# A change to a kernel

A Trainium2 kernel in raw Bass. Each change is traced through the code before it is run; then its result is given, and at the end why.

## The inputs

From the reference program:

~~~python
kernel_name = 'mk_cond_resid_d2_seqx_r2_c152d2'
~~~

The reference program's inputs, by name, type and shape:

~~~text
x: float32 [4, 1024, 1024]
fside_BxSx1_0: float32 [4, 1024, 1]
cond_2048: float32 [4, 1024]
L1_cond_W_emb: float32 [1024, 2048]
L1_cond_b_emb: float32 [2048]
L1_cond_g_norm: float32 [1024]
L1_cond_W_qkv: float32 [1024, 3072]
L1_cond_g_q: float32 [64]
L1_cond_g_k: float32 [64]
L1_cond_W_out: float32 [1024, 1024]
~~~

## The kernel

This version passes the check below. Parts that the changes do not touch are left out, as marked.

~~~python
from contextlib import ExitStack
import concourse.bass as bass
from concourse import mybir
F32 = mybir.dt.float32
F32R = mybir.dt.float32r
BF16 = mybir.dt.bfloat16
I32 = mybir.dt.int32
U8 = mybir.dt.uint8
ALU = mybir.AluOpType
ACT = mybir.ActivationFunctionType
AX = mybir.AxisListType.X
P = 128
LOWEST = -3.4028234663852886e38
SIGN = -2147483648
def wait(e, sem, value):
    if not isinstance(value, int) or value > 0:
        e.wait_ge(sem, value)
def wait_apart(e, sem, value, passed):
    e.wait_ge(sem, value)
    if not isinstance(value, int):
        e.sem_inc(passed, 1)
def cond_block(nc, x, s_in, cond, w_emb, b_emb, g_norm, w_qkv, g_q, g_k, w_out, out, ctx):
    B, N, D = x.shape
    T = N // P
    KT = D // P
    DH = g_q.shape[0]
    HEADS = D // DH
    PAIRS = HEADS // 2
    TOPK = 10240
    STEPS = 32
    UNROLL = 8
    WARM = 12
    EPS = 1e-6
    HALF = N // 2
    CHUNK = T * N // 4
    NC = B * KT
    assert T == 8 and KT == 8 and PAIRS == 8 and HALF == 512 and DH == 64
    def sem(name):
        return ctx.enter_context(nc.semaphore(name))
    def sb(name, shape, dt=F32):
        return ctx.enter_context(nc.sbuf_tensor(name, shape, dt))
    keys = sb("keys", [P, T, N])
    wh = sb("wh", [P, KT, 3, P], F32R)
    pt = sb("pt", [P, 2, N])
    stage = sb("stage", [P, 4, P], F32R)
    sq = sb("sq", [P, 4, DH])
    qkn = sb("qkn", [P, 2, 4, DH])
    otok = sb("otok", [P, T, P])
    ostg = sb("ostg", [P, N])
    trash = sb("trash", [P, CHUNK], U8)
# ... lines 51 to 71 left out
    flip2 = sb("flip2", [P, 2], I32)
    thr_f = thr.bitcast(F32)
    inner = ExitStack()
    xn = inner.enter_context(nc.sbuf_tensor("xn", [P, 2, KT, N], F32R))
    wl = inner.enter_context(nc.sbuf_tensor("wl", [P, KT, 3, P], F32R))
    v2 = inner.enter_context(nc.sbuf_tensor("v2", [P, 2, T, 2, DH + 1], F32))
    heads_t = inner.enter_context(nc.sbuf_tensor("heads_t", [DH + 1, N], F32))
    sB0 = inner.enter_context(nc.sbuf_tensor("sB0", [P, 4, N], F32R))
    sA0 = inner.enter_context(nc.sbuf_tensor("sA0", [P, 4, N], F32R))
    sB1 = inner.enter_context(nc.sbuf_tensor("sB1", [P, 4, N], F32R))
    sA1 = inner.enter_context(nc.sbuf_tensor("sA1", [P, 4, N], F32R))
    inner.close()
    sA, sB = [sA0, sA1], [sB0, sB1]
    wemb_v = sb("wemb", [P, KT, 2 * N])
    wf = sb("wf", [P, KT, 3, P])
    oTt = sb("oTt", [P, 2, KT, P])
    sb("v2_rest", [P, 2 * T * 2 * (DH + 1) - 2 * N])
    xtmp = sb("xtmp", [P, 2, HALF])
    wo = sb("wo", [P, KT, N])
    xin = sb("xin", [P, 2, N])
    xr = sb("xr", [P, 4, N])
# ... lines 93 to 96 left out
    w_full, w_high, w_low = (a[:].rearrange("p k s c -> p (k s c)") for a in (wf, wh, wl))
    tb = eqm
    mask = xr[:].rearrange("p a n -> p (a n)").bitcast(BF16)
    ones = stage[:].rearrange("p a n -> p (a n)").bitcast(BF16)[:, 0:HALF]
    mask_cuts = [0, 3072, 5632, 7168, T * N]
    cond_rows = pt[0:B, :, :]
    xres, yout = pt[:, 0, :], pt[:, 1, :]
    pst = ctx.enter_context(nc.psum_tensor("pst", [P, 4, HALF], F32))
    ppv = ctx.enter_context(nc.psum_tensor("ppv", [P, 2, HALF], F32))
    pax = ctx.enter_context(nc.psum_tensor("pax", [P, 2, HALF], F32))
    paxr = pax[:].bitcast(F32R)
    d_par, d_wemb, d_gqk, d_s, d_tb, d_w, d_wo = (
        sem(n) for n in ("d_par", "d_wemb", "d_gqk", "d_s", "d_tb", "d_w", "d_wo"))
# ... lines 110 to 115 left out
        sem(n) for n in ("c_pool", "c_cst", "c_par", "c_parT", "c_cnd", "c_rows", "c_cndT"))
    k_max, k_key, k_exp, k_diag = sem("k_max"), sem("k_key"), sem("k_exp"), sem("k_diag")
    passed = sem("passed")
    y_mask, y_sum, y_up = sem("y_mask"), sem("y_sum"), sem("y_up")
    z_init, z_cnt, z_sum, z_tot, z_up = (sem(n) for n in ("z_init", "z_cnt", "z_sum", "z_tot", "z_up"))
    f_dve, f_tri, f_x1, f_sq, f_rs, f_xr, f_xt, f_ev = (
        sem(n) for n in ("f_dve", "f_tri", "f_x1", "f_sq", "f_rs", "f_xr", "f_xt", "f_ev"))
    a_qkv, a_sq, a_v, a_ss, a_rs, a_hi, a_lo, a_tr, a_ev, a_row, a_g, a_qk = (
        sem(n) for n in ("a_qkv", "a_sq", "a_v", "a_ss", "a_rs", "a_hi", "a_lo", "a_tr", "a_ev", "a_row", "a_g", "a_qk"))
    m_s, m_mx, m_cb, m_row, m_ev = (sem(n) for n in ("m_s", "m_mx", "m_cb", "m_row", "m_ev"))
    t_st, t_ex, t_pv, t_mv, t_tk, t_rl, t_on, t_ot, t_oe = (
        sem(n) for n in ("t_st", "t_ex", "t_pv", "t_mv", "t_tk", "t_rl", "t_on", "t_ot", "t_oe"))
    o_wi, o_mm, o_add = sem("o_wi"), sem("o_mm"), sem("o_add")
    d_ost = sem("d_ost")
    d_oin = [sem(f"d_oin{t}") for t in range(2)]
    w_h, w_l, f_lo, c_one = (sem(n) for n in ("w_h", "w_l", "f_lo", "c_one"))
    oT_scr = nc.dram_tensor("oT_scr", [D, N], F32, kind="Internal").ap()
    oT_pairs = oT_scr.rearrange("(i p) n -> p i n", p=P)
    x_v = x.rearrange("b (p t) n -> b p t n", t=T)
    out_v = out.rearrange("b (p t) n -> b p t n", t=T)
    wqkv_v = w_qkv.rearrange("(k p) (s i c) -> p k s i c", p=P, s=3, i=PAIRS)
    def qkv_bank(alone, t):
        return ppv[:, 0, :] if alone and t % 2 else pax[:, 0, :]
    def max_banks(alone, j):
        return ppv if alone and (j + j // T) % 2 else pax
    def heads_of(k, t):
        return ostg[:, t * P:(t + 1) * P] if k == KT - 1 else oTt[:, t % 2, k, :]
    CST = 2
    class Sync:
        def __init__(self, e):
            self.e = e
        def setup(self):
# ... lines 148 to 153 left out
            e.dma_start(gqk[:, 0, :], g_q.partition_broadcast(P)).then_inc(d_gqk, 16)
            e.dma_start(gqk[:, 1, :], g_k.partition_broadcast(P)).then_inc(d_gqk, 16)
            e.dma_start(wemb_v[:], w_emb.rearrange("(k p) n -> p k n", p=P)).then_inc(d_wemb, 16)
            self.load_w(0)
            e.sem_inc(d_ost, 16)
        def load_keys(self, b):
            e = self.e
            for t in range(T):
                e.dma_start(keys[:, t, :], x_v[b, :, t, :]).then_inc(d_key[t], 16)
                if t == 0:
                    e.dma_start(tb[:], cond[b, :].partition_broadcast(P)).then_inc(d_tb, 16)
        def load_w(self, i):
            for s in range(3):
                self.e.dma_start(wf[:, :, s, :], wqkv_v[:, :, s, i, :]).then_inc(d_w, 16)
        def search_alone(self, b):
            pass
        def x_tile(self, b, t):
            self.e.dma_start(xin[:, t % 2, :], x_v[b, :, t, :]).then_inc(d_xin[t % 2], 16)
# ... lines 172 to 202 left out
                            self.residual(ob, t + 1, c)
                    if t + 2 < T:
                        self.heads_tile(ob, t + 2)
        def heads_tile(self, b, t):
            e = self.e
            if t > 1:
                e.wait_ge(o_mm, 2 * T * b + 2 * (t - 1))
            e.dma_start(oTt[:, t % 2, 0:KT - 1, :],
                        oT_pairs[:, 0:KT - 1, t * P:(t + 1) * P]).then_inc(d_oin[t % 2], 16)
        def residual(self, b, t, c):
            self.e.dma_start(xres[:, c * HALF:(c + 1) * HALF],
                             out_v[b, :, t, c * HALF:(c + 1) * HALF]).then_inc(d_res[c], 16)
        def prep_alone(self, b, kb):
            e = self.e
            if kb is not None:
                e.wait_ge(f_xr, T * (b + 1))
                self.load_keys(kb)
            e.wait_ge(a_qkv, T * (PAIRS * b + 1))
            self.load_w(1)
        def pair(self, b, i, par, search, prep, first):
            e, gp = self.e, PAIRS * b + i
            if not first:
                for h in range(2):
                    e.wait_ge(t_oe, 2 * (gp - 1) + h + 1)
                    e.dma_start(oT_pairs[:, i - 1, h * HALF:(h + 1) * HALF],
                                ostg[:, h * HALF:(h + 1) * HALF]).then_inc(d_ost, 16)
            if prep:
                wait_apart(e, a_qkv, T * (gp + 2), passed)
                self.load_w((i + 2) % PAIRS)
            else:
                e.wait_ge(t_pv, CST + 2 * T * gp)
                e.dma_start(wo[:], w_out.rearrange("(k p) n -> p k n", p=P)).then_inc(d_wo, 16)
        def finish(self):
            for c in range(2):
                self.e.wait_ge(d_y[c], 16 * T * B)
                self.e.wait_ge(d_x1[c], 16 * T // 2 * B)
    class Pool:
        def __init__(self, e):
            self.e = e
        def setup(self):
# ... lines 243 to 255 left out
            e.wait_ge(a_g, 1)
            for t in range(T):
                self.keys_tile(0, t)
            self.split_w(0)
        def split_w(self, n):
            e = self.e
            for c in range(3):
                cols = slice(c * N, (c + 1) * N)
                e.wait_ge(w_h, 3 * n + c + 1)
                e.tensor_tensor(w_low[:, cols], w_full[:, cols], w_high[:, cols].bitcast(F32),
                                ALU.subtract).then_inc(w_l, 1)
        def keys_tile(self, b, t):
            e, k = self.e, T * b + t
            wait_apart(e, k_key, 3 * k + 3, passed)
            e.affine_select(out=keys[:, t, :], in_=keys[:, t, :], compare_op=ALU.not_equal, fill=LOWEST,
                            base=t, pattern=[[-1, N]], channel_multiplier=T).then_inc(k_diag, 1)
            wait_apart(e, k_diag, k + 1, passed)
        def search_alone(self, b):
            pass
        def boundary(self, ob, fb):
# ... lines 276 to 278 left out
            for t in range(T):
# ... lines 280 to 284 left out
                if t % 4 == 3:
                    for k in range(KT):
                        m = 2 * KT * fb + KT * (t // 4) + k
                        cols = slice(t // 4 * HALF, (t // 4 + 1) * HALF)
                        e.wait_ge(f_ev, m + 1)
                        e.tensor_tensor(xn[:, 1, k, cols], xtmp[:, k % 2, :], xn[:, 0, k, cols].bitcast(F32),
                                        ALU.subtract).then_inc(f_lo, 1)
        def prep_tile(self, gp, t):
            e, u = self.e, T * gp + t
            cols = slice(4 * (t % 2), 4 * (t % 2) + 4)
            st, qk = stage, qkn[:, t % 2]
            wait_apart(e, a_ss, u + 1, passed)
            e.tensor_scalar(rs[:, cols], ss[:, cols], 1.0 / DH, EPS, ALU.mult, ALU.add).then_inc(a_rs, 1)
            e.wait_ge(a_rs, 4 * u + 1)
            e.tensor_tensor(rs[:, cols], rs[:, cols], half4[:], ALU.pow).then_inc(a_rs, 1)
            wait_apart(e, a_qk, u + 1, passed)
            e.wait_ge(a_rs, 4 * u + 2)
            e.tensor_tensor(qk, qk, rs[:, cols].unsqueeze(2).broadcast_to([P, 4, DH]), ALU.mult).then_inc(a_rs, 1)
            e.wait_ge(a_rs, 4 * u + 3)
            e.tensor_tensor(qk[:, 0:2, :], qk[:, 0:2, :], gain_qk[:].unsqueeze(1).broadcast_to([P, 2, DH]),
                            ALU.mult).then_inc(a_rs, 1)
            if not isinstance(u, int) or u > 0:
                wait_apart(e, a_tr, u, passed)
            wait_apart(e, a_rs, 4 * u + 4, passed)
            e.tensor_copy(st[:, 0:2, 0:DH], qk[:, 0:2, :])
            e.tensor_copy(st[:, 2:4, DH:P], qk[:, 2:4, :]).then_inc(a_hi, 1)
        def prep_rows(self, gp, par, tiles):
            e = self.e
            wait_apart(e, a_qkv, T * gp + 1, passed)
            wait_apart(e, a_hi, tiles, passed)
            wait_apart(e, w_l, 3 * (gp + 1), passed)
            e.memset(sA[par][DH:DH + 1, 0:2, :].bitcast(F32), 0.0).then_inc(a_row, 1)
            e.memset(sA[par][DH:DH + 1, 2:4, :].bitcast(F32), -1.0).then_inc(a_row, 1)
            wait_apart(e, a_row, 2 * (gp + 1), passed)
        def prep_alone(self, b, kb):
            gp = PAIRS * b
            for t in range(T):
                self.prep_tile(gp, t)
                if t == 0:
                    e = self.e
                    wait_apart(e, a_qkv, T * gp + 1, passed)
                    e.memset(v2[:, :, :, :, DH:DH + 1], 1.0).then_inc(c_one, 1)
                    wait_apart(e, c_one, b + 1, passed)
                    self.prep_rows(gp, 0, T * gp + 1)
                if kb is not None and t > 0:
                    self.keys_tile(kb, t - 1)
            if kb is not None:
                self.keys_tile(kb, T - 1)
            self.split_w(gp + 1)
        def pair(self, b, i, par, search, prep, first):
            e, gp = self.e, PAIRS * b + i
            if prep:
                self.prep_rows(gp + 1, 1 - par, T * (gp + 1))
            else:
                wait_apart(e, d_wo, 16 * (b + 1), passed)
                for k in range(KT):
                    cols = slice(k * P, (k + 1) * P)
                    w = e.tensor_tensor(wo[:, k, cols], wo[:, k, cols], ident, ALU.add)
                w.then_inc(o_wi, 1)
            for t in range(T):
                if prep:
                    self.prep_tile(gp + 1, t)
            if prep:
                self.split_w(gp + 2)
        def finish(self):
            pass
    class Scalar:
        def __init__(self, e):
            self.e = e
        def setup(self):
# ... lines 355 to 358 left out
            e.activation(carry[:], half4[:, 0:1], ACT.Copy).then_inc(t_ex, CST)
            e.wait_ge(c_par, 1)
            e.activation(paramsT[:], pax[:, 0, 0:NC + 24], ACT.Copy).then_inc(c_parT, 1)
            for c in range(3):
                self.split_w(0, c)
        def split_w(self, n, c):
            e, cols = self.e, slice(c * N, (c + 1) * N)
            e.wait_ge(d_w, 48 * (n + 1))
            e.activation(w_high[:, cols], w_full[:, cols], ACT.Copy).then_inc(w_h, 1)
        def keys_tile(self, b, t):
            e, k = self.e, T * b + t
            e.wait_ge(k_max, 2 * k + 2)
            e.activation(keys[:, t, :], keys[:, t, :], ACT.Exp, bias=knm[:, t:t + 1],
                         accum_out=kz[:, t:t + 1]).then_inc(k_exp, 1)
        def search_alone(self, b):
            pass
        def boundary(self, ob, fb):
# ... lines 376 to 379 left out
            if fb is not None:
                for g in range(2):
# ... lines 382 to 395 left out
                    for k in range(KT):
                        m = 2 * KT * fb + KT * g + k
                        wait_apart(e, f_xt, m + 1, passed)
                        e.activation(xn[:, 0, k, g * HALF:(g + 1) * HALF], ppv[:, k % 2, :], ACT.Identity,
                                     scale=gain[:, k, bass.ds(fb, 1)], bias=gain[:, KT + k, bass.ds(fb, 1)])
                        if not isinstance(m, int) or m > 1:
                            wait_apart(e, f_lo, m - 1, passed)
                        e.activation(xtmp[:, k % 2, :], ppv[:, k % 2, :], ACT.Identity,
                                     scale=gain[:, k, bass.ds(fb, 1)],
                                     bias=gain[:, KT + k, bass.ds(fb, 1)]).then_inc(f_ev, 1)
            if ob is not None:
# ... lines 407 to 413 left out
        def prep_tile(self, gp, par, t, alone=False, z=None):
            e, u = self.e, T * gp + t
            bank = qkv_bank(alone, t)
            e.wait_ge(a_qkv, u + 1)
            if z is not None:
                self.search_tot(z)
            wait(e, a_ss, u)
            e.activation(sq[:].rearrange("p h d -> p (h d)"), bank[:, 0:4 * DH], ACT.Square).then_inc(a_sq, 1)
            wait(e, a_lo, u - 1)
            e.activation(qkn[:, t % 2].rearrange("p h d -> p (h d)"), bank[:, 0:4 * DH], ACT.Copy).then_inc(a_qk, 1)
            e.activation(v2[:, par, t, :, 0:DH], bank[:, 4 * DH:6 * DH].rearrange("p (h d) -> p h d", h=2),
                         ACT.Copy).then_inc(a_v, 1)
        def stack_tile(self, gp, par, t):
            e, u = self.e, T * gp + t
            e.wait_ge(a_tr, u + 1)
            src = pax[:, 1, :].rearrange("p (h c) -> p h c", h=4)
            cols = slice(t * P, (t + 1) * P)
            e.activation(sB[par][:, :, cols], src, ACT.Copy)
            e.activation(sA[par][0:DH, 2:4, cols], src[DH:P, 2:4, :], ACT.Copy)
            e.activation(sA[par][0:DH, 0:2, cols], src[0:DH, 0:2, :], ACT.Copy).then_inc(a_ev, 1)
        def max_row(self, gp, par, hh):
            e = self.e
            e.wait_ge(m_row, 2 * gp + hh + 1)
            e.activation(sA[par][DH:DH + 1, hh, :], pax[DH:DH + 1, :, :].rearrange("p a b -> p (a b)"),
                         ACT.Copy).then_inc(m_ev, 1)
        def exp(self, gp, hh, kt):
            e, w = self.e, T * (2 * gp + hh) + kt
            e.wait_ge(t_st, w + 1)
            e.wait_ge(t_pv, CST + w - 1)
            e.activation(pt[:, kt % 2, :], pst[:, 2 * (kt % 2):2 * (kt % 2) + 2, :].rearrange("p a b -> p (a b)"),
                         ACT.Exp, scale=DH ** -0.5).then_inc(t_ex, 1)
        def out_move(self, gp, hh):
            e, g = self.e, 2 * gp + hh
            e.wait_ge(t_pv, CST + T * (g + 1))
            e.activation(heads_t[:], ppv[0:DH + 1, :, :].rearrange("p a b -> p (a b)"), ACT.Copy).then_inc(t_mv, 1)
        def out_rows(self, gp, h, stored):
            e = self.e
            wait_apart(e, t_ot, 2 * gp + h + 1, passed)
            if stored is not None:
                e.wait_ge(d_ost, 32 * stored + 16)
            e.activation(ostg[:, h * HALF:(h + 1) * HALF], pax[:, 1, :], ACT.Copy).then_inc(t_oe, 1)
        def prep_alone(self, b, kb):
            gp = PAIRS * b
            for t in range(T):
                self.prep_tile(gp, 0, t, True)
                if kb is not None:
                    self.keys_tile(kb, t)
                if t > 1:
                    self.stack_tile(gp, 0, t - 2)
            self.stack_tile(gp, 0, T - 2)
            self.stack_tile(gp, 0, T - 1)
            for c in range(3):
                self.split_w(gp + 1, c)
            self.max_row(gp, 0, 0)
        def pair(self, b, i, par, search, prep, first):
            gp = PAIRS * b + i
            self.exp(gp, 0, 0)
            self.max_row(gp, par, 1)
            for t in range(T):
                if t < T - 1:
                    self.exp(gp, 0, t + 1)
                else:
                    self.exp(gp, 1, 0)
                    self.out_move(gp, 0)
                if t == 0 and not first:
                    self.out_rows(gp - 1, 0, (PAIRS - 1) * b + i - 1)
                if prep:
                    if t > 1:
                        self.stack_tile(gp + 1, 1 - par, t - 2)
                    self.prep_tile(gp + 1, 1 - par, t, z=step_before(b, i, t) if search else None)
                elif search and t in (0, 4):
                    self.search_tot(step_before(b, i, t // 2))
                if t == 0 and not first:
                    self.out_rows(gp - 1, 1, None)
            for t in range(T):
                if t < T - 1:
                    self.exp(gp, 1, t + 1)
                if search and not prep and t in (0, 4, 7):
                    self.search_tot(STEPS * b + 4 * i + {0: 1, 4: 2, 7: 3}[t])
                if prep and t < 2:
                    self.stack_tile(gp + 1, 1 - par, T - 2 + t)
                if prep and t == T // 2:
                    self.max_row(gp + 1, 1 - par, 0)
                if prep and t in (3, 5, 6):
                    self.split_w(gp + 2, (3, 5, 6).index(t))
            self.out_move(gp, 1)
        def finish(self):
            pass
    class Vector:
        def __init__(self, e):
            self.e = e
# ... lines 505 to 673 left out
        def row_max(self, gp, j, alone=False):
# ... lines 675 to 693 left out
        def prep_alone(self, b, kb):
            gp = PAIRS * b
            for t in range(T):
                if kb is not None:
                    self.keys_first(kb, t)
                self.prep_sums(gp, t)
                if t > 0:
                    self.prep_split(gp, t - 1)
                if kb is not None and t > 0:
                    self.keys_last(kb, t - 1)
            self.prep_split(gp, T - 1)
            if kb is not None:
                self.keys_last(kb, T - 1)
            for j in range(2 * T):
                self.row_max(gp, j, True)
        def pair(self, b, i, par, search, prep, first):
            gp = PAIRS * b + i
            if search and first:
                self.search_init(b + 1)
            z = STEPS * b + 4 * i
            for t in range(T):
                before = step_before(b, i, t) if search else None
                if prep:
                    self.prep_sums(gp + 1, t)
                    if t == T - 1:
                        self.normalise(gp, 0)
                    if t > 0:
                        self.prep_split(gp + 1, t - 1)
                    if before is not None:
                        self.search_update(before)
                    if search:
                        self.search_count(z + t // 2, 2 * (t % 2))
                    if t == T - 1:
                        self.prep_split(gp + 1, t)
                    if search:
                        self.search_count(z + t // 2, 2 * (t % 2) + 1)
                else:
                    if t == T // 2:
                        self.normalise(gp, 0)
                    if before is not None:
                        self.search_update(before)
                    if search:
                        self.search_count(z + t // 2, 2 * (t % 2))
                        self.search_count(z + t // 2, 2 * (t % 2) + 1)
            if search and not prep:
                self.search_update(z + 3)
            if prep:
                for j in range(2 * T):
                    self.row_max(gp + 1, j)
            self.normalise(gp, 1)
        def finish(self):
            pass
    class Tensor:
        def __init__(self, e):
            self.e = e
# ... lines 749 to 829 left out
            i.then_inc(o_mm, 1)
        def prep_tile(self, gp, t, alone=False, z=None):
            e, u = self.e, T * gp + t
            if t == 0:
                e.wait_ge(w_l, 3 * (gp + 1))
            elif t > 1 or not alone:
                e.wait_ge(a_v, u - 1 if alone else u)
            for k in range(KT):
                for m, (a, w) in enumerate(((0, wh), (0, wl), (1, wh))):
                    i = e.matmul(qkv_bank(alone, t)[:, 0:6 * DH], xn[:, a, k, t * P:(t + 1) * P],
                                 w[:, k, :, :].rearrange("p s c -> p (s c)"), start=(k == 0 and m == 0),
                                 stop=(k == KT - 1 and m == 2))
            i.then_inc(a_qkv, 1)
            if z is not None:
                self.search_sum(z)
        def search_sum(self, z):
            e = self.e
            e.wait_ge(z_cnt, CST + 4 * z + 4)
            e.matmul(pax[:, 0, 6 * DH:6 * DH + 4], allp[:], cnt[:, 0:4], start=True, stop=True).then_inc(z_sum, 1)
        def transpose_tile(self, gp, t):
            e, u = self.e, T * gp + t
            e.wait_ge(a_lo, u + 1)
            if t > 0:
                e.wait_ge(a_ev, u)
            for h in range(4):
                i = e.transpose(paxr[:, 1, h * P:(h + 1) * P], stage[:, h, :], identr[:])
            i.then_inc(a_tr, 1)
        def score_max(self, gp, par, j, alone=False):
# ... lines 858 to 871 left out
        def max_row(self, gp, hh):
            e = self.e
            e.wait_ge(m_cb, 2 * gp + hh + 1)
            for q in range(T):
                i = e.matmul(pax[0:DH + 1, q // 4, (q % 4) * P:(q % 4 + 1) * P], mz[:, hh, q:q + DH + 1],
                             identr[:], start=True, stop=True)
            i.then_inc(m_row, 1)
        def scores(self, gp, par, hh, kt):
            e, w = self.e, T * (2 * gp + hh) + kt
            if kt == 0:
                e.wait_ge(m_ev, 2 * gp + hh + 1)
            e.wait_ge(t_ex, CST + w - 1)
            for m, (op, k) in enumerate(((sA[par], DH + 1), (sB[par], P))):
                for c in range(2):
                    i = e.matmul(pst[:, 2 * (kt % 2) + c, :], op[0:k, 2 + hh, kt * P:(kt + 1) * P],
                                 op[0:k, hh, c * HALF:(c + 1) * HALF], start=(m == 0), stop=(m == 1),
                                 skip_group_check=True)
            i.then_inc(t_st, 1)
        def values(self, gp, par, hh, kt, between=None, first=None):
            e, w = self.e, T * (2 * gp + hh) + kt
            if kt == 0:
                if first is not None:
                    e.wait_ge(c_one, first)
                e.wait_ge(t_on, CST + 2 * gp + hh)
            e.wait_ge(t_ex, CST + w + 1)
            for c in range(2):
                i = e.matmul(ppv[0:DH + 1, c, :], v2[:, par, kt, hh, :], pt[:, kt % 2, c * HALF:(c + 1) * HALF],
                             start=(kt == 0), stop=(kt == T - 1))
                if c == 0 and between is not None:
                    between()
            i.then_inc(t_pv, 1)
        def out_tokens(self, gp, hh):
            e, g = self.e, 2 * gp + hh
# ... lines 905 to 919 left out
        def prep_alone(self, b, kb):
            e, gp = self.e, PAIRS * b
            wait(e, t_oe, 2 * gp)
            e.wait_ge(f_lo, 2 * KT * (b + 1))
            if isinstance(gp, int) and gp == 0:
                e.wait_ge(c_cndT, 2)
                e.wait_ge(d_gqk, 32)
            for t in range(T):
                self.prep_tile(gp, t, True)
                if t > 1:
                    self.transpose_tile(gp, t - 2)
            self.transpose_tile(gp, T - 2)
            self.transpose_tile(gp, T - 1)
            for j in range(2 * T):
                self.score_max(gp, 0, j, True)
                if j == T:
                    self.max_row(gp, 0)
        def pair(self, b, i, par, search, prep, first):
            e, gp = self.e, PAIRS * b + i
            self.scores(gp, par, 0, 0)
            if not first:
                self.out_tokens(gp - 1, 1)
            self.max_row(gp, 1)
            for t in range(T):
                if t < T - 1:
                    self.scores(gp, par, 0, t + 1)
                else:
                    self.scores(gp, par, 1, 0)
                self.values(gp, par, 0, t, first=b + 1 if first and t == 0 else None)
                if t == 0:
                    e.wait_ge(m_ev, 2 * gp + 2)
                    if not first:
                        self.out_rows(gp - 1, 0)
                if prep and t > 1:
                    if t == 2 and not first:
                        e.wait_ge(t_oe, 2 * gp)
                    self.transpose_tile(gp + 1, t - 2)
                if prep:
                    self.prep_tile(gp + 1, t, z=step_before(b, i, t) if search else None)
                elif search and t in (0, 4):
                    self.search_sum(step_before(b, i, t // 2))
                if t == 0 and not first:
                    self.out_rows(gp - 1, 1)
            gaps = ["row" if n == 9 else (n if n < 8 else n - 2 if n > 9 else None)
                    for n in range(3 * T - 6)] if prep else [None] * (3 * T - 6)
            def fill():
                what = gaps.pop(0)
                if what == "row":
                    self.max_row(gp + 1, 0)
                elif what is not None:
                    self.score_max(gp + 1, 1 - par, what)
            self.out_tokens(gp, 0)
            self.scores(gp, par, 1, 1)
            if prep:
                self.transpose_tile(gp + 1, T - 2)
            self.scores(gp, par, 1, 2)
            self.values(gp, par, 1, 0)
            if search and not prep:
                self.search_sum(STEPS * b + 4 * i + 1)
            if prep:
                self.transpose_tile(gp + 1, T - 1)
            self.values(gp, par, 1, 1)
            fill()
            for t in range(2, T):
                if t < T - 1:
                    self.scores(gp, par, 1, t + 1)
                    fill()
                self.values(gp, par, 1, t, fill)
                fill()
                if search and not prep and t in (4, 7):
                    self.search_sum(STEPS * b + 4 * i + {4: 2, 7: 3}[t])
        def finish(self):
            pass
    F_STEPS = 8 + 4 * T
    def step_before(b, i, t):
        if t % 2 or (isinstance(i, int) and i == 0 and t == 0):
            return None
        return STEPS * b + 4 * i + t // 2 - 1
# ... lines 998 to 1014 left out
        def _(e):
            program(Sync(e))
# ... lines 1017 to 1028 left out
NAMES = ["x", "fside_BxSx1_0", "cond_2048", "L1_cond_W_emb", "L1_cond_b_emb", "L1_cond_g_norm",
         "L1_cond_W_qkv", "L1_cond_g_q", "L1_cond_g_k", "L1_cond_W_out"]
def kernel(**inputs):
# ... lines 1032 to 1036 left out
    for name in NAMES:
        a = np.ascontiguousarray(inputs[name])
        arrays[f"in_{name}"] = a
        args.append(nc.dram_tensor(f"in_{name}", a.shape, mybir.dt.from_np(a.dtype), kind="ExternalInput").ap())
    args.append(nc.dram_tensor("out_x", arrays["in_x"].shape, F32, kind="ExternalOutput").ap())
# ... lines 1042 to 1046 left out
~~~

## The check

Each version is built for the chip and then run in the instruction-level simulator with its race detector on. The run must end, and the outputs must be finite and agree with the reference within bounds. A version can fail by a data race, a semaphore race, a deadlock, NaN or inf, wrong values, a read of memory that it has not written, or a refusal by the build. The simulator fills memory that was never written with NaN and refuses most reads of bytes that still belong to an earlier tile.

## Change 1, to the kernel above

~~~diff
--- before.py
+++ after.py
@@ -41,10 +41,9 @@
         return ctx.enter_context(nc.sbuf_tensor(name, shape, dt))
     keys = sb("keys", [P, T, N])
     wh = sb("wh", [P, KT, 3, P], F32R)
-    pt = sb("pt", [P, 2, N])
     stage = sb("stage", [P, 4, P], F32R)
     sq = sb("sq", [P, 4, DH])
-    qkn = sb("qkn", [P, 2, 4, DH])
+    qkn = sb("qkn", [P, 2, 6, DH])
     otok = sb("otok", [P, T, P])
     ostg = sb("ostg", [P, N])
     trash = sb("trash", [P, CHUNK], U8)
@@ -72,21 +71,31 @@
     flip2 = sb("flip2", [P, 2], I32)
     thr_f = thr.bitcast(F32)
     inner = ExitStack()
-    xn = inner.enter_context(nc.sbuf_tensor("xn", [P, 2, KT, N], F32R))
+    xh = inner.enter_context(nc.sbuf_tensor("xh", [P, KT, N], F32R))
+    xl = inner.enter_context(nc.sbuf_tensor("xl", [P, 3, KT, P], F32R))
+    vh = inner.enter_context(nc.sbuf_tensor("vh", [P, 2, T, 2, DH + 1], F32R))
+    vl = inner.enter_context(nc.sbuf_tensor("vl", [P, 2, T, 2, DH], F32R))
+    ph = inner.enter_context(nc.sbuf_tensor("ph", [P, 2, N], F32R))
+    heads_t = inner.enter_context(nc.sbuf_tensor("heads_t", [DH + 1, N], F32))
     wl = inner.enter_context(nc.sbuf_tensor("wl", [P, KT, 3, P], F32R))
-    v2 = inner.enter_context(nc.sbuf_tensor("v2", [P, 2, T, 2, DH + 1], F32))
-    heads_t = inner.enter_context(nc.sbuf_tensor("heads_t", [DH + 1, N], F32))
+    pl = inner.enter_context(nc.sbuf_tensor("pl", [P, 2, N], F32R))
     sB0 = inner.enter_context(nc.sbuf_tensor("sB0", [P, 4, N], F32R))
     sA0 = inner.enter_context(nc.sbuf_tensor("sA0", [P, 4, N], F32R))
     sB1 = inner.enter_context(nc.sbuf_tensor("sB1", [P, 4, N], F32R))
     sA1 = inner.enter_context(nc.sbuf_tensor("sA1", [P, 4, N], F32R))
     inner.close()
+    inner = ExitStack()
+    inner.enter_context(nc.sbuf_tensor("below_v", [P, KT * N + 3 * N], F32))
+    oTt = inner.enter_context(nc.sbuf_tensor("oTt", [P, 2, KT, P], F32))
+    inner.enter_context(nc.sbuf_tensor("above_v", [P, 3 * N + 32], F32))
+    xlo = inner.enter_context(nc.sbuf_tensor("xlo", [P, 4, HALF], F32R))
+    inner.close()
     sA, sB = [sA0, sA1], [sB0, sB1]
     wemb_v = sb("wemb", [P, KT, 2 * N])
+    sb("spare", [P, 32])
+    xtmp = sb("xtmp", [P, 4, HALF])
     wf = sb("wf", [P, KT, 3, P])
-    oTt = sb("oTt", [P, 2, KT, P])
-    sb("v2_rest", [P, 2 * T * 2 * (DH + 1) - 2 * N])
-    xtmp = sb("xtmp", [P, 2, HALF])
+    pf = sb("pf", [P, 2, N])
     wo = sb("wo", [P, KT, N])
     xin = sb("xin", [P, 2, N])
     xr = sb("xr", [P, 4, N])
@@ -99,8 +108,8 @@
     mask = xr[:].rearrange("p a n -> p (a n)").bitcast(BF16)
     ones = stage[:].rearrange("p a n -> p (a n)").bitcast(BF16)[:, 0:HALF]
     mask_cuts = [0, 3072, 5632, 7168, T * N]
-    cond_rows = pt[0:B, :, :]
-    xres, yout = pt[:, 0, :], pt[:, 1, :]
+    cond_rows = pf[0:B, :, :]
+    xres, yout = pf[:, 0, :], pf[:, 1, :]
     pst = ctx.enter_context(nc.psum_tensor("pst", [P, 4, HALF], F32))
     ppv = ctx.enter_context(nc.psum_tensor("ppv", [P, 2, HALF], F32))
     pax = ctx.enter_context(nc.psum_tensor("pax", [P, 2, HALF], F32))
@@ -120,16 +129,22 @@
     z_init, z_cnt, z_sum, z_tot, z_up = (sem(n) for n in ("z_init", "z_cnt", "z_sum", "z_tot", "z_up"))
     f_dve, f_tri, f_x1, f_sq, f_rs, f_xr, f_xt, f_ev = (
         sem(n) for n in ("f_dve", "f_tri", "f_x1", "f_sq", "f_rs", "f_xr", "f_xt", "f_ev"))
-    a_qkv, a_sq, a_v, a_ss, a_rs, a_hi, a_lo, a_tr, a_ev, a_row, a_g, a_qk = (
-        sem(n) for n in ("a_qkv", "a_sq", "a_v", "a_ss", "a_rs", "a_hi", "a_lo", "a_tr", "a_ev", "a_row", "a_g", "a_qk"))
+    a_qkv, a_sq, a_vh, a_vs, a_ss, a_rs, a_hi, a_lo, a_tr, a_ev, a_row, a_g, a_qk = (
+        sem(n) for n in ("a_qkv", "a_sq", "a_vh", "a_vs", "a_ss", "a_rs", "a_hi", "a_lo", "a_tr", "a_ev", "a_row",
+                         "a_g", "a_qk"))
     m_s, m_mx, m_cb, m_row, m_ev = (sem(n) for n in ("m_s", "m_mx", "m_cb", "m_row", "m_ev"))
-    t_st, t_ex, t_pv, t_mv, t_tk, t_rl, t_on, t_ot, t_oe = (
-        sem(n) for n in ("t_st", "t_ex", "t_pv", "t_mv", "t_tk", "t_rl", "t_on", "t_ot", "t_oe"))
+    t_st, t_eh, t_ex, t_lo, t_pv, t_mv, t_tk, t_rl, t_on, t_ot, t_oe = (
+        sem(n) for n in ("t_st", "t_eh", "t_ex", "t_lo", "t_pv", "t_mv", "t_tk", "t_rl", "t_on", "t_ot", "t_oe"))
     o_wi, o_mm, o_add = sem("o_wi"), sem("o_mm"), sem("o_add")
     d_ost = sem("d_ost")
     d_oin = [sem(f"d_oin{t}") for t in range(2)]
     w_h, w_l, f_lo, c_one = (sem(n) for n in ("w_h", "w_l", "f_lo", "c_one"))
+    d_wst, d_w2, d_xst = sem("d_wst"), sem("d_w2"), sem("d_xst")
+    d_xl = [sem(f"d_xl{r}") for r in range(3)]
     oT_scr = nc.dram_tensor("oT_scr", [D, N], F32, kind="Internal").ap()
+    xl_scr = nc.dram_tensor("xl_scr", [T, P, KT * P], F32, kind="Internal").ap()
+    xl_parts = xl_scr.rearrange("t p (k c) -> p t k c", k=KT)
+    w_scr = nc.dram_tensor("w_scr", [PAIRS, P, 2, KT * 3 * P], F32, kind="Internal").ap()
     oT_pairs = oT_scr.rearrange("(i p) n -> p i n", p=P)
     x_v = x.rearrange("b (p t) n -> b p t n", t=T)
     out_v = out.rearrange("b (p t) n -> b p t n", t=T)
@@ -141,6 +156,7 @@
     def heads_of(k, t):
         return ostg[:, t * P:(t + 1) * P] if k == KT - 1 else oTt[:, t % 2, k, :]
     CST = 2
+    SPLIT_ORDER = [*range(1, PAIRS), 0]
     class Sync:
         def __init__(self, e):
             self.e = e
@@ -154,8 +170,14 @@
             e.dma_start(gqk[:, 0, :], g_q.partition_broadcast(P)).then_inc(d_gqk, 16)
             e.dma_start(gqk[:, 1, :], g_k.partition_broadcast(P)).then_inc(d_gqk, 16)
             e.dma_start(wemb_v[:], w_emb.rearrange("(k p) n -> p k n", p=P)).then_inc(d_wemb, 16)
-            self.load_w(0)
             e.sem_inc(d_ost, 16)
+            for m, i in enumerate(SPLIT_ORDER):
+                wait(e, d_wst, 32 * m)
+                for c in range(3):
+                    e.dma_start(wf[:, :, c, :], wqkv_v[:, :, c, i, :]).then_inc(d_w, 16)
+                e.wait_ge(w_l, 3 * (m + 1))
+                e.dma_start(w_scr[i, :, 0, :], w_high.bitcast(F32)).then_inc(d_wst, 16)
+                e.dma_start(w_scr[i, :, 1, :], w_low.bitcast(F32)).then_inc(d_wst, 16)
         def load_keys(self, b):
             e = self.e
             for t in range(T):
@@ -163,8 +185,19 @@
                 if t == 0:
                     e.dma_start(tb[:], cond[b, :].partition_broadcast(P)).then_inc(d_tb, 16)
         def load_w(self, i):
-            for s in range(3):
-                self.e.dma_start(wf[:, :, s, :], wqkv_v[:, :, s, i, :]).then_inc(d_w, 16)
+            self.e.dma_start(w_high.bitcast(F32), w_scr[i, :, 0, :]).then_inc(d_w2, 16)
+            self.e.dma_start(w_low.bitcast(F32), w_scr[i, :, 1, :]).then_inc(d_w2, 16)
+        def load_xl(self, gp, t):
+            e, u = self.e, T * gp + t
+            wait(e, a_qkv, u - 2)
+            e.dma_start(xl[:, u % 3].rearrange("p k c -> p (k c)").bitcast(F32), xl_scr[t]).then_inc(d_xl[u % 3], 16)
+        def store_xl(self, b, g):
+            e = self.e
+            for k in range(KT):
+                m = 2 * KT * b + KT * g + k
+                e.wait_ge(f_lo, m + 1)
+                e.dma_start(xl_parts[:, 4 * g:4 * g + 4, k, :],
+                            xlo[:, k % 4, :].bitcast(F32).rearrange("p (t c) -> p t c", t=4)).then_inc(d_xst, 16)
         def search_alone(self, b):
             pass
         def x_tile(self, b, t):
@@ -203,6 +236,8 @@
                             self.residual(ob, t + 1, c)
                     if t + 2 < T:
                         self.heads_tile(ob, t + 2)
+                if fb is not None and t % 4 == 3:
+                    self.store_xl(fb, t // 4)
         def heads_tile(self, b, t):
             e = self.e
             if t > 1:
@@ -213,21 +248,30 @@
             self.e.dma_start(xres[:, c * HALF:(c + 1) * HALF],
                              out_v[b, :, t, c * HALF:(c + 1) * HALF]).then_inc(d_res[c], 16)
         def prep_alone(self, b, kb):
-            e = self.e
-            if kb is not None:
-                e.wait_ge(f_xr, T * (b + 1))
-                self.load_keys(kb)
-            e.wait_ge(a_qkv, T * (PAIRS * b + 1))
+            e, gp = self.e, PAIRS * b
+            for t in range(T):
+                if t % 4 == 0:
+                    e.wait_ge(d_xst, 16 * (2 * KT * b + KT * (t // 4 + 1)))
+                self.load_xl(gp, t)
+                if t == 2 and kb is not None:
+                    e.wait_ge(f_xr, T * (b + 1))
+                    self.load_keys(kb)
+            e.wait_ge(a_qkv, T * (gp + 1))
             self.load_w(1)
         def pair(self, b, i, par, search, prep, first):
             e, gp = self.e, PAIRS * b + i
+            if prep:
+                for t in range(3):
+                    self.load_xl(gp + 1, t)
             if not first:
                 for h in range(2):
                     e.wait_ge(t_oe, 2 * (gp - 1) + h + 1)
                     e.dma_start(oT_pairs[:, i - 1, h * HALF:(h + 1) * HALF],
                                 ostg[:, h * HALF:(h + 1) * HALF]).then_inc(d_ost, 16)
             if prep:
-                wait_apart(e, a_qkv, T * (gp + 2), passed)
+                for t in range(3, T):
+                    self.load_xl(gp + 1, t)
+                e.wait_ge(a_qkv, T * (gp + 2))
                 self.load_w((i + 2) % PAIRS)
             else:
                 e.wait_ge(t_pv, CST + 2 * T * gp)
@@ -256,7 +300,9 @@
             e.wait_ge(a_g, 1)
             for t in range(T):
                 self.keys_tile(0, t)
-            self.split_w(0)
+            e.sem_inc(t_lo, CST)
+            for m in range(PAIRS):
+                self.split_w(m)
         def split_w(self, n):
             e = self.e
             for c in range(3):
@@ -287,12 +333,12 @@
                         m = 2 * KT * fb + KT * (t // 4) + k
                         cols = slice(t // 4 * HALF, (t // 4 + 1) * HALF)
                         e.wait_ge(f_ev, m + 1)
-                        e.tensor_tensor(xn[:, 1, k, cols], xtmp[:, k % 2, :], xn[:, 0, k, cols].bitcast(F32),
+                        e.tensor_tensor(xlo[:, k % 4, :], xtmp[:, k % 4, :], xh[:, k, cols].bitcast(F32),
                                         ALU.subtract).then_inc(f_lo, 1)
-        def prep_tile(self, gp, t):
+        def prep_tile(self, gp, par, t):
             e, u = self.e, T * gp + t
             cols = slice(4 * (t % 2), 4 * (t % 2) + 4)
-            st, qk = stage, qkn[:, t % 2]
+            st, qk, v = stage, qkn[:, t % 2, 0:4], qkn[:, t % 2, 4:6]
             wait_apart(e, a_ss, u + 1, passed)
             e.tensor_scalar(rs[:, cols], ss[:, cols], 1.0 / DH, EPS, ALU.mult, ALU.add).then_inc(a_rs, 1)
             e.wait_ge(a_rs, 4 * u + 1)
@@ -308,44 +354,52 @@
             wait_apart(e, a_rs, 4 * u + 4, passed)
             e.tensor_copy(st[:, 0:2, 0:DH], qk[:, 0:2, :])
             e.tensor_copy(st[:, 2:4, DH:P], qk[:, 2:4, :]).then_inc(a_hi, 1)
+            e.tensor_copy(vh[:, par, t, :, 0:DH], v).then_inc(a_vh, 1)
+            e.wait_ge(a_vh, u + 1)
+            e.tensor_tensor(vl[:, par, t], v, vh[:, par, t, :, 0:DH].bitcast(F32), ALU.subtract).then_inc(a_vs, 1)
+        def low(self, gp, hh, kt):
+            e, w = self.e, T * (2 * gp + hh) + kt
+            e.wait_ge(t_ex, CST + w + 1)
+            e.tensor_tensor(pl[:, kt % 2, :], pf[:, kt % 2, :], ph[:, kt % 2, :].bitcast(F32),
+                            ALU.subtract).then_inc(t_lo, 1)
         def prep_rows(self, gp, par, tiles):
             e = self.e
-            wait_apart(e, a_qkv, T * gp + 1, passed)
-            wait_apart(e, a_hi, tiles, passed)
-            wait_apart(e, w_l, 3 * (gp + 1), passed)
+            e.wait_ge(a_qkv, T * gp + 1)
+            e.wait_ge(a_vs, tiles)
             e.memset(sA[par][DH:DH + 1, 0:2, :].bitcast(F32), 0.0).then_inc(a_row, 1)
             e.memset(sA[par][DH:DH + 1, 2:4, :].bitcast(F32), -1.0).then_inc(a_row, 1)
             wait_apart(e, a_row, 2 * (gp + 1), passed)
         def prep_alone(self, b, kb):
             gp = PAIRS * b
             for t in range(T):
-                self.prep_tile(gp, t)
+                self.prep_tile(gp, 0, t)
                 if t == 0:
                     e = self.e
-                    wait_apart(e, a_qkv, T * gp + 1, passed)
-                    e.memset(v2[:, :, :, :, DH:DH + 1], 1.0).then_inc(c_one, 1)
+                    ones_col = vh[:].bitcast(F32).rearrange("p a t h d -> p (a t h) d")[:, :, DH:DH + 1]
+                    e.memset(ones_col, 1.0).then_inc(c_one, 1)
                     wait_apart(e, c_one, b + 1, passed)
                     self.prep_rows(gp, 0, T * gp + 1)
                 if kb is not None and t > 0:
                     self.keys_tile(kb, t - 1)
             if kb is not None:
                 self.keys_tile(kb, T - 1)
-            self.split_w(gp + 1)
         def pair(self, b, i, par, search, prep, first):
             e, gp = self.e, PAIRS * b + i
-            if prep:
-                self.prep_rows(gp + 1, 1 - par, T * (gp + 1))
-            else:
-                wait_apart(e, d_wo, 16 * (b + 1), passed)
+            self.low(gp, 0, 0)
+            for t in range(T):
+                self.low(gp, (t + 1) // T, (t + 1) % T)
+                if prep:
+                    self.prep_tile(gp + 1, 1 - par, t)
+                    if t == 1:
+                        self.prep_rows(gp + 1, 1 - par, T * (gp + 1) + 2)
+            if not prep:
+                e.wait_ge(d_wo, 16 * (b + 1))
                 for k in range(KT):
                     cols = slice(k * P, (k + 1) * P)
                     w = e.tensor_tensor(wo[:, k, cols], wo[:, k, cols], ident, ALU.add)
                 w.then_inc(o_wi, 1)
-            for t in range(T):
-                if prep:
-                    self.prep_tile(gp + 1, t)
-            if prep:
-                self.split_w(gp + 2)
+            for t in range(1, T):
+                self.low(gp, 1, t)
         def finish(self):
             pass
     class Scalar:
@@ -359,11 +413,13 @@
             e.activation(carry[:], half4[:, 0:1], ACT.Copy).then_inc(t_ex, CST)
             e.wait_ge(c_par, 1)
             e.activation(paramsT[:], pax[:, 0, 0:NC + 24], ACT.Copy).then_inc(c_parT, 1)
-            for c in range(3):
-                self.split_w(0, c)
+            for m in range(PAIRS):
+                for c in range(3):
+                    self.split_w(m, c)
         def split_w(self, n, c):
             e, cols = self.e, slice(c * N, (c + 1) * N)
             e.wait_ge(d_w, 48 * (n + 1))
+            wait(e, d_wst, 32 * n)
             e.activation(w_high[:, cols], w_full[:, cols], ACT.Copy).then_inc(w_h, 1)
         def keys_tile(self, b, t):
             e, k = self.e, T * b + t
@@ -396,11 +452,10 @@
                     for k in range(KT):
                         m = 2 * KT * fb + KT * g + k
                         wait_apart(e, f_xt, m + 1, passed)
-                        e.activation(xn[:, 0, k, g * HALF:(g + 1) * HALF], ppv[:, k % 2, :], ACT.Identity,
+                        e.activation(xh[:, k, g * HALF:(g + 1) * HALF], ppv[:, k % 2, :], ACT.Identity,
                                      scale=gain[:, k, bass.ds(fb, 1)], bias=gain[:, KT + k, bass.ds(fb, 1)])
-                        if not isinstance(m, int) or m > 1:
-                            wait_apart(e, f_lo, m - 1, passed)
-                        e.activation(xtmp[:, k % 2, :], ppv[:, k % 2, :], ACT.Identity,
+                        wait(e, d_xst, 16 * (m - 3))
+                        e.activation(xtmp[:, k % 4, :], ppv[:, k % 2, :], ACT.Identity,
                                      scale=gain[:, k, bass.ds(fb, 1)],
                                      bias=gain[:, KT + k, bass.ds(fb, 1)]).then_inc(f_ev, 1)
             if ob is not None:
@@ -420,9 +475,8 @@
             wait(e, a_ss, u)
             e.activation(sq[:].rearrange("p h d -> p (h d)"), bank[:, 0:4 * DH], ACT.Square).then_inc(a_sq, 1)
             wait(e, a_lo, u - 1)
-            e.activation(qkn[:, t % 2].rearrange("p h d -> p (h d)"), bank[:, 0:4 * DH], ACT.Copy).then_inc(a_qk, 1)
-            e.activation(v2[:, par, t, :, 0:DH], bank[:, 4 * DH:6 * DH].rearrange("p (h d) -> p h d", h=2),
-                         ACT.Copy).then_inc(a_v, 1)
+            wait(e, a_vs, u - 1)
+            e.activation(qkn[:, t % 2].rearrange("p h d -> p (h d)"), bank[:, 0:6 * DH], ACT.Copy).then_inc(a_qk, 1)
         def stack_tile(self, gp, par, t):
             e, u = self.e, T * gp + t
             e.wait_ge(a_tr, u + 1)
@@ -440,8 +494,9 @@
             e, w = self.e, T * (2 * gp + hh) + kt
             e.wait_ge(t_st, w + 1)
             e.wait_ge(t_pv, CST + w - 1)
-            e.activation(pt[:, kt % 2, :], pst[:, 2 * (kt % 2):2 * (kt % 2) + 2, :].rearrange("p a b -> p (a b)"),
-                         ACT.Exp, scale=DH ** -0.5).then_inc(t_ex, 1)
+            src = pst[:, 2 * (kt % 2):2 * (kt % 2) + 2, :].rearrange("p a b -> p (a b)")
+            e.activation(ph[:, kt % 2, :], src, ACT.Exp, scale=DH ** -0.5).then_inc(t_eh, 1)
+            e.activation(pf[:, kt % 2, :], src, ACT.Exp, scale=DH ** -0.5).then_inc(t_ex, 1)
         def out_move(self, gp, hh):
             e, g = self.e, 2 * gp + hh
             e.wait_ge(t_pv, CST + T * (g + 1))
@@ -462,8 +517,6 @@
                     self.stack_tile(gp, 0, t - 2)
             self.stack_tile(gp, 0, T - 2)
             self.stack_tile(gp, 0, T - 1)
-            for c in range(3):
-                self.split_w(gp + 1, c)
             self.max_row(gp, 0, 0)
         def pair(self, b, i, par, search, prep, first):
             gp = PAIRS * b + i
@@ -494,8 +547,6 @@
                     self.stack_tile(gp + 1, 1 - par, T - 2 + t)
                 if prep and t == T // 2:
                     self.max_row(gp + 1, 1 - par, 0)
-                if prep and t in (3, 5, 6):
-                    self.split_w(gp + 2, (3, 5, 6).index(t))
             self.out_move(gp, 1)
         def finish(self):
             pass
@@ -830,13 +881,18 @@
             i.then_inc(o_mm, 1)
         def prep_tile(self, gp, t, alone=False, z=None):
             e, u = self.e, T * gp + t
-            if t == 0:
-                e.wait_ge(w_l, 3 * (gp + 1))
+            if t == 0 and gp == 0:
+                e.wait_ge(w_l, 3 * PAIRS)
+            elif t == 0:
+                e.wait_ge(d_w2, 32 * gp)
             elif t > 1 or not alone:
-                e.wait_ge(a_v, u - 1 if alone else u)
-            for k in range(KT):
-                for m, (a, w) in enumerate(((0, wh), (0, wl), (1, wh))):
-                    i = e.matmul(qkv_bank(alone, t)[:, 0:6 * DH], xn[:, a, k, t * P:(t + 1) * P],
+                e.wait_ge(a_qk, u - 1 if alone else u)
+            for m, (a, w) in enumerate(((xh[:, :, t * P:(t + 1) * P], wh), (xh[:, :, t * P:(t + 1) * P], wl),
+                                        (xl[:, u % 3], wh))):
+                if m == 2:
+                    e.wait_ge(d_xl[u % 3], 16 * (u // 3 + 1))
+                for k in range(KT):
+                    i = e.matmul(qkv_bank(alone, t)[:, 0:6 * DH], a[:, k, :],
                                  w[:, k, :, :].rearrange("p s c -> p (s c)"), start=(k == 0 and m == 0),
                                  stop=(k == KT - 1 and m == 2))
             i.then_inc(a_qkv, 1)
@@ -893,12 +949,21 @@
                 if first is not None:
                     e.wait_ge(c_one, first)
                 e.wait_ge(t_on, CST + 2 * gp + hh)
-            e.wait_ge(t_ex, CST + w + 1)
+            if kt == 0:
+                e.wait_ge(a_vs, T * (gp + 1))
+            e.wait_ge(t_eh, w + 1)
             for c in range(2):
-                i = e.matmul(ppv[0:DH + 1, c, :], v2[:, par, kt, hh, :], pt[:, kt % 2, c * HALF:(c + 1) * HALF],
-                             start=(kt == 0), stop=(kt == T - 1))
-                if c == 0 and between is not None:
-                    between()
+                e.matmul(ppv[0:DH + 1, c, :], vh[:, par, kt, hh, :], ph[:, kt % 2, c * HALF:(c + 1) * HALF],
+                         start=(kt == 0), stop=False, skip_group_check=True)
+            for c in range(2):
+                e.matmul(ppv[0:DH, c, :], vl[:, par, kt, hh, :], ph[:, kt % 2, c * HALF:(c + 1) * HALF],
+                         start=False, stop=False, skip_group_check=True)
+            if between is not None:
+                between()
+            e.wait_ge(t_lo, CST + w + 1)
+            for c in range(2):
+                i = e.matmul(ppv[0:DH + 1, c, :], vh[:, par, kt, hh, :], pl[:, kt % 2, c * HALF:(c + 1) * HALF],
+                             start=False, stop=(kt == T - 1), skip_group_check=True)
             i.then_inc(t_pv, 1)
         def out_tokens(self, gp, hh):
             e, g = self.e, 2 * gp + hh
@@ -920,7 +985,7 @@
         def prep_alone(self, b, kb):
             e, gp = self.e, PAIRS * b
             wait(e, t_oe, 2 * gp)
-            e.wait_ge(f_lo, 2 * KT * (b + 1))
+            e.wait_ge(f_ev, 2 * KT * (b + 1))
             if isinstance(gp, int) and gp == 0:
                 e.wait_ge(c_cndT, 2)
                 e.wait_ge(d_gqk, 32)
@@ -960,8 +1025,7 @@
                     self.search_sum(step_before(b, i, t // 2))
                 if t == 0 and not first:
                     self.out_rows(gp - 1, 1)
-            gaps = ["row" if n == 9 else (n if n < 8 else n - 2 if n > 9 else None)
-                    for n in range(3 * T - 6)] if prep else [None] * (3 * T - 6)
+            gaps = [None, *range(T), None, "row", *range(T, 2 * T), None] if prep else [None] * (3 * T - 4)
             def fill():
                 what = gaps.pop(0)
                 if what == "row":
@@ -972,22 +1036,18 @@
             self.scores(gp, par, 1, 1)
             if prep:
                 self.transpose_tile(gp + 1, T - 2)
-            self.scores(gp, par, 1, 2)
-            self.values(gp, par, 1, 0)
-            if search and not prep:
-                self.search_sum(STEPS * b + 4 * i + 1)
-            if prep:
-                self.transpose_tile(gp + 1, T - 1)
-            self.values(gp, par, 1, 1)
-            fill()
-            for t in range(2, T):
-                if t < T - 1:
-                    self.scores(gp, par, 1, t + 1)
+            for t in range(T):
+                self.values(gp, par, 1, t, fill if t > 0 else None)
+                if t == 0 and prep:
+                    self.transpose_tile(gp + 1, T - 1)
+                if t + 2 < T:
+                    self.scores(gp, par, 1, t + 2)
+                if t > 0:
                     fill()
-                self.values(gp, par, 1, t, fill)
-                fill()
-                if search and not prep and t in (4, 7):
-                    self.search_sum(STEPS * b + 4 * i + {4: 2, 7: 3}[t])
+                if t > 1:
+                    fill()
+                if search and not prep and t in (0, 4, 7):
+                    self.search_sum(STEPS * b + 4 * i + {0: 1, 4: 2, 7: 3}[t])
         def finish(self):
             pass
     F_STEPS = 8 + 4 * T
~~~

### Trace

**Step 1. Hunks.**
- SBUF: `pt` goes and `qkn` grows to six columns of `DH`. `xn` becomes `xh` plus a three-slot ring `xl`. `v2` becomes `vh`/`vl`, and `ph`, `pl`, `pf`, `xlo` and a four-slot `xtmp` are added. `oTt` moves.
- `cond_rows`, `xres` and `yout` move onto `pf`.
- Semaphores: `a_v` goes. New are `a_vh, a_vs, t_eh, t_lo, d_wst, d_w2, d_xst, d_xl[3]`. DRAM scratch `xl_scr` and `w_scr` is added.
- Sync: setup loads and stores eight weight groups. `load_w` reads `w_scr`. `load_xl` and `store_xl` are new.
- Pool: eight splits in setup, `xlo` in the boundary, value split, `low`, and new order in `pair`.
- Scalar: eight splits in setup, a `d_xst` wait before `xtmp`, one six-`DH` copy, two exps.
- PE: `prep_tile` reads `xh` and `xl`, `values` has three products, `gaps` has 20 entries.

**Step 2. SBUF offsets, in bytes from the start of the overlay.** `xh` 0–32768, `xl` –45056, `vh` –53376, `vl` –61568, `ph` –69760, `heads_t` –73856, `wl` –86144, `pl` –94336, then four 16384-byte stacks to 159872. The second stack gives `below_v` –45056, `oTt` –53248, `above_v` –65664, `xlo` –73856. Outside: `wemb` –65536, `spare` –65664, `xtmp` –73856, `wf` –86144, `pf` –94336. So `xlo` is `xtmp`, `wl` is `wf` and `pl` is `pf`, byte for byte. Each subtraction is elementwise in place. Net space is −8192 for `pt`, +1024 for `qkn` and +4096 for the overlay, so the total shrinks.

**Step 3. Do `ph` and `pf` get reused too early?** `exp` waits `t_pv >= CST + w - 1`, which is values w−2 complete. `values` reads `ph` after `t_eh >= w + 1` and `pl` after `t_lo >= CST + w + 1`. The final product carries `t_pv`. For w=2 the wait is 3, which is values 0 done, so slot 0 is free. The wait on `t_pv` closes it.

**Step 4. Fill count.** `gaps` holds 1+8+1+1+8+1 = 20. The loop calls `fill` seven times inside `values`, seven times for `t > 0` and six times for `t > 1`, which is 20. No pop on an empty list.

**Step 5. PSUM group in `values`.** `vh*ph` has start at kt=0 and covers rows 0–64. `vl*ph` writes rows 0–63 with `start=False` and accumulates on set bits. Each `c` is its own bank. The group holds together.

**Step 6. `xl` ring.** Load u waits `a_qkv >= u - 2`, so tile u−3 has been read. PE waits `d_xl[u % 3] >= 16*(u//3+1)`. For u=3 that is slot 0 at 32, and its load was issued only after tile 0. Each slot has one load in flight, so these counts are unambiguous. `d_xl[u % 3]` needs an int u. The loop structure is in the omitted `program`, so whether u is an int cannot be decided here.

**Step 7. Setup order.** Scalar's `split_w(1, 0)` waits for `d_wst >= 32`. That needs Sync's store after `w_l >= 3`, and Pool reaches it only after `keys_tile(0, t)` on `k_key`. Whether Scalar runs its batch-0 `keys_tile` before the split loop lies in the omitted lines of setup. No cycle can be shown.

**Step 8. `d_xst` in the boundary: which stores does the wait name?** Scalar writes `xtmp[:, k % 4, :]` after `wait(e, d_xst, 16 * (m - 3))`. At m=4 it wants 16, meaning store 0 has finished reading slot 0. Sync issues store m after `f_lo >= m + 1`, with no wait for earlier stores. Pool's `f_lo` follows `f_ev`, and Scalar has already posted `f_ev` for m=0..3. So stores 0, 1, 2 and 3 can all be outstanding on one semaphore. Value 16 can be made of increments of stores 1 to 3 while store 0 still reads. The DMA page of the Trainium skill says that engines finish independently, and that two DMAs in flight on one semaphore can fill each other's count. It also says that completion is not FIFO per issuing engine. Nothing printed orders store 0 before store 1.

**Step 9. A middle trip, the last one, and the reader.** m=8 wants 80 while stores 0–7 may be issued, and m=15 wants 192 with up to fifteen issued. In `prep_alone`, `e.wait_ge(d_xst, 16 * (2 * KT * b + KT * (t // 4 + 1)))` at t=0, b=0 wants 128. By then `store_xl(fb, 1)` has been issued too, so sixteen stores can contribute 256. At t=4 the wait is 256, a full count and sound. The partial wait of step 8 remains open.

**Step 10. `d_wst` after the last split.** Sync waits `32 * m` up to m=7, which is 224, and Scalar's highest wait is also 224. Stores of m=7 raise it to 256, and no printed wait asks for that; the name is new, so old unseen lines cannot hold it. `load_w(1)` in `prep_alone` then writes `w_high` and `w_low`, waiting only on `a_qkv >= 8`. That orders it after the matmuls, not after the m=7 stores that read the same bytes. `load_w(0)` at i=6 also reads `w_scr[0]`, which those stores write. This is an unordered pair in SBUF and in DRAM, later than step 8.

**Step 11. `d_w2`.** `load_w(1)` gives 32 before gp=1, and seven more loads bring 256 before gp=8. The waits `32 * gp` are full counts, and the next load follows `a_qkv`. Sound.

**Step 12. Values and rows.** `prep_rows` waits `a_vs >= T*(gp+1)+2` after tile 1 of the next pair, which Pool has itself issued. Scalar rewrites `qkn` after `a_lo` and `a_vs` reach u−1, so tile u−2 is read. The ones column is written before `c_one`. Nothing opens here. `ph` slot 1 shares bytes with `xlo` slots 0 and 1. The full 256 wait at t=4 gates `load_xl`, then `a_qkv`, then Scalar's exps, and so closes that overlap.

**Step 13. Weighing.** Two ordering faults stand. The partial `d_xst` waits come first, in the first feature boundary at m=4, and recur with every tile group. The missing 256 on `d_wst` comes after, as a plain data race at `load_w(1)`. Both vanish only if same-queue DMAs are treated as completing in order, which the skill denies. The forecast is a semaphore race on `d_xst`, with a data race the next likeliest label.

Verdict before the run: it fails with a semaphore race (chance of passing: 22 in 100).

### Result

The version failed with a semaphore race.

~~~text
SemaphoreRace: Activation (I-7355) waits for semaphore $192 d_xst >= 16, which can be met by SP (I-147) (incremented it to 16) and also by SP (I-149) (incremented it to 32): on hardware the wait may pass after either.
~~~

## Trying a fix

Steps 8 and 9 found it: Activation's I-7355 wants `d_xst` at 16, yet SP's I-147 and I-149 share that semaphore. Each `xlo` slot needs its own, also in `prep_alone`. Step 10's missing `d_wst` wait for 256 is mended too.

~~~diff
--- before.py
+++ after.py
@@ -140,5 +140,6 @@
     d_oin = [sem(f"d_oin{t}") for t in range(2)]
     w_h, w_l, f_lo, c_one = (sem(n) for n in ("w_h", "w_l", "f_lo", "c_one"))
-    d_wst, d_w2, d_xst = sem("d_wst"), sem("d_w2"), sem("d_xst")
+    d_wst, d_w2 = sem("d_wst"), sem("d_w2")
+    d_xst = [sem(f"d_xst{r}") for r in range(4)]
     d_xl = [sem(f"d_xl{r}") for r in range(3)]
     oT_scr = nc.dram_tensor("oT_scr", [D, N], F32, kind="Internal").ap()
@@ -179,4 +180,5 @@
                 e.dma_start(w_scr[i, :, 0, :], w_high.bitcast(F32)).then_inc(d_wst, 16)
                 e.dma_start(w_scr[i, :, 1, :], w_low.bitcast(F32)).then_inc(d_wst, 16)
+            e.wait_ge(d_wst, 32 * PAIRS)
         def load_keys(self, b):
             e = self.e
@@ -198,5 +200,5 @@
                 e.wait_ge(f_lo, m + 1)
                 e.dma_start(xl_parts[:, 4 * g:4 * g + 4, k, :],
-                            xlo[:, k % 4, :].bitcast(F32).rearrange("p (t c) -> p t c", t=4)).then_inc(d_xst, 16)
+                            xlo[:, k % 4, :].bitcast(F32).rearrange("p (t c) -> p t c", t=4)).then_inc(d_xst[k % 4], 16)
         def search_alone(self, b):
             pass
@@ -252,5 +254,6 @@
             for t in range(T):
                 if t % 4 == 0:
-                    e.wait_ge(d_xst, 16 * (2 * KT * b + KT * (t // 4 + 1)))
+                    for r in range(4):
+                        e.wait_ge(d_xst[r], 16 * (4 * b + 2 * (t // 4 + 1)))
                 self.load_xl(gp, t)
                 if t == 2 and kb is not None:
@@ -455,5 +458,5 @@
                         e.activation(xh[:, k, g * HALF:(g + 1) * HALF], ppv[:, k % 2, :], ACT.Identity,
                                      scale=gain[:, k, bass.ds(fb, 1)], bias=gain[:, KT + k, bass.ds(fb, 1)])
-                        wait(e, d_xst, 16 * (m - 3))
+                        wait(e, d_xst[k % 4], 16 * (4 * fb + 2 * g + k // 4))
                         e.activation(xtmp[:, k % 4, :], ppv[:, k % 2, :], ACT.Identity,
                                      scale=gain[:, k, bass.ds(fb, 1)],
~~~

Store m + 4 follows `f_lo`, hence `f_ev`, hence Activation's wait for store m, so each slot's semaphore has one store in flight. At t=0 the third store of a slot is ordered after the two counted. Each batch adds 64 per slot. The `d_wst` wait closes both overlaps of the last split. Three more semaphores are needed. The left-out boundary lines could still hide a cycle between Sync's stores and Activation, so a pass is likely but not certain. Chance of passing: 66 in 100.

The patched version passed the check.

The run confirms that the four `d_xst` semaphores cure the race with the split scheme kept; the patched version was not run on a chip. The forecast's "closes both overlaps" is not shown: the later full `d_xst` waits already cover the last split's stores. So the `d_wst` wait looks like extra order; it gives up overlapping those stores with Sync's next work.

## Why change 1 failed

The deciding rule is in the message (different increments can meet one wait) and in the Trainium skill's DMA page: engines finish independently, completion is not FIFO per issuing engine, and each in-flight slot needs its own semaphore. Before the change, Scalar's reuse of `xtmp` waited on `f_lo`, raised by Pool alone. A chip could be harmed (not run): `xtmp` and `xlo` share bytes, so Scalar could overwrite slot 0 while store 0 still reads it.

The trace in hindsight. Step 8 decided it, and step 9's 80, 192, 128 and 256 recount correctly. Step 10 is false in one point, and step 13 builds on it: `load_w(1)` does not wait only on `a_qkv`. Sync has earlier, at t = 4 of the same `prep_alone`, waited for the full `d_xst` count of 256.

By the DMA page each engine's semaphore increment lands only after every earlier write from that engine. The later `xlo` stores span 128 partitions and so use all 16 engines, as the `w_scr` stores do, and Sync waits for their full counts before `load_w(1)`. That covers the m = 7 stores, so step 10's unordered pair is not supported, and the failing run did not report it.

The pass of the patched version settles two doubts for the checker. Step 6's `d_xl[u % 3]` builds, and step 7 shows no deadlock. Both steps rested partly on left-out lines, and said so.

To carry over. When a change adds DMA stores from a ring of buffers, count how many can be in flight on one semaphore at each partial wait; a wait below the full issued count names its stores only where each increment that it does not count is ordered after the wait or after the increments that it counts, as in the patched `prep_alone` at t = 0. Give each slot its own semaphore where the next store on that slot follows the wait.
